# A change to a kernel

A Trainium2 kernel in raw Bass. Each change is traced through the code before it is run; then its result is given, and at the end why.

## The inputs

From the reference program:

~~~python
kernel_name = 'mk_adaln_d1_jaxref_r4_60af2d'
~~~

The reference program's inputs, by name, type and shape:

~~~text
L0_attn_x: float32 [4, 2048, 256]
L0_attn_Wq: float32 [256, 256]
L0_attn_Wk: float32 [256, 256]
L0_attn_Wv: float32 [256, 256]
L0_attn_Wo: float32 [256, 256]
L0_attn_bo: float32 [256]
L0_attn_proj: float32 [16, 64, 16]
L0_ffn_router_prob: float32 [4, 512, 4]
L0_ffn_norm_w: float32 [256]
L0_ffn_norm_b: float32 [256]
L0_ffn_q_w: float32 [256, 256]
L0_ffn_q_b: float32 [256]
L0_ffn_k_w: float32 [256, 256]
L0_ffn_k_b: float32 [256]
L0_ffn_v_w: float32 [256, 256]
L0_ffn_v_b: float32 [256]
L0_ffn_o_w: float32 [256, 256]
L0_ffn_o_b: float32 [256]
L0_c: float32 [4, 256]
L0_wmod: float32 [256, 1536]
~~~

## The kernel

This version passes the check below. Parts that the changes do not touch are left out, as marked.

~~~python
from contextlib import ExitStack
import concourse.bass as bass
from concourse import mybir
F32 = mybir.dt.float32
F32R = mybir.dt.float32r
ALU = mybir.AluOpType
ACT = mybir.ActivationFunctionType
AX = mybir.AxisListType
P = 128
CH = 512
TPC = CH // P
PARTS = ((0, 0), (0, 1), (1, 0))
HP = P // 2
# ... lines 14 to 16 left out
class Chain:
    def __init__(self, eng, sem):
        self.eng, self.sem, self.base, self.n, self.outer = eng, sem, 0, 0, []
    def __call__(self, ins):
        ins.then_inc(self.sem, 1)
        self.n += 1
        self.eng.wait_ge(self.sem, self.base + self.n)
    def enter(self, i, per):
        self.outer.append((self.base, self.n, per))
        self.base, self.n = self.base + self.n + i * per, 0
    def leave(self, trips):
        assert self.n == self.outer[-1][2], self.n
        self.base, n, per = self.outer.pop()
        self.n = n + per * trips
def adaln_block(nc, x, Wq, Wk, Wv, Wo, bo, proj, norm_w, norm_b, q_w, q_b, k_w, k_b, v_w, v_b, o_w, o_b,
                cond, wmod, out):
    B, T, D = x.shape
    NH, NM, DK = proj.shape
    H2N, EXPERTS = 8, 4
    DH = D // H2N
    KD = D // P
    NT, NC = T // P, T // CH
    GR = NH * NM // P
    assert NC == EXPERTS and NT == NC * TPC and KD == 2 and GR == 8
# ... lines 41 to 43 left out
    width = [D >> e for e in range(EXPERTS)]
    expert = (3, 1, 0, 2)
    slot_of = {e: s for s, e in enumerate(expert)}
    results = (3, 2, 1, 0)
    stages = [[(0, 3)]]
    stages += [[(h, c), (h + 1, c)] for h, c in ((0, 1), (0, 2), (2, 1), (0, 0), (2, 0), (4, 0), (6, 0))]
    units = [unit for stage in stages for unit in stage]
    assert sorted(units) == [(h, c) for h in range(H2N) for c in range(NC) if h * DH < width[c]]
    first_of = [units.index(stage[0]) for stage in stages]
# ... lines 53 to 55 left out
    MAXU = TPC * NC
    SLOTS = len(stages) * STEPS
# ... lines 58 to 62 left out
    LOOK, EARLY = 24, 4
    INSIDE = (NC - 1) * EARLY
    stream = [(0, i, kc) for kc in expert for i in range(TPC)]
    stream += [(u, i, kc) for u in range(1, NU) for i in range(TPC) for kc in range(NC)]
    last_of = {u: p for p, (u, _, _) in enumerate(stream)}
    RECIPROCALS = ((3, 54), (2, 56), (1, 58), (0, 60))
    OUT_SLOTS = {3: 58, 2: 60, 1: 62}
    PER_P = 17
    LAG = 4
    SETUP_BANK = (0, 1, 7, 2, 6, 7, 0, 1)
    PIECES = (1, 2, 3, 4, 5, 6, 7, 10, 12, 14, 16, 18)
    k_scr = nc.dram_tensor("k_scr", (2, D, T), F32, kind="Internal").ap()
    q_scr = nc.dram_tensor("q_scr", (2, D, T), F32, kind="Internal").ap()
    mod_scr = nc.dram_tensor("mod_scr", (B, 4 * D), F32, kind="Internal").ap()
    one_scr = nc.dram_tensor("one_scr", (KS6, T), F32, kind="Internal").ap()
    with ExitStack() as ctx:
        def sb(name, shape, dt=F32, stack=ctx):
            return stack.enter_context(nc.sbuf_tensor(name, shape, dt))
        def sem(name):
            return ctx.enter_context(nc.semaphore(name))
        X = sb("X", [P, NT, D])
        W1T = sb("W1T", [P, 2, KD, 2 * D], F32R)
        WvT = sb("WvT", [P, KD, D])
        WoT = sb("WoT", [P, KD, D])
        WoG, BOG = sb("WoG", [P, KD, D]), sb("BOG", [P, D])
        W2T = sb("W2T", [P, KD, 3 * D])
        OWT = sb("OWT", [P, KD, D])
        OWG = sb("OWG", [P, KD, D])
        PB = sb("PB", [P, 2, 2, CH], F32R)
        MODB = sb("MODB", [P, B, 4, D])
        MODC = sb("MODC", [P, 2, KD, B])
        BO, OBE = sb("BO", [P, D]), sb("OBE", [P, sum(width)])
        COLS = sb("COLS", [P, 5, KD])
        COLM = sb("COLM", [P, 2, 2])
        QBS = sb("QBS", [P, KD])
        ident = sb("ident", [P, P])
        ones = sb("ones", [P, DH])
        minus_half = sb("minus_half", [P, NT])
        STAT = sb("STAT", [P, NT, 6])
        MV = sb("MV", [P, NT, 2])
        VE = sb("VE", [P, NT])
        RSTD = sb("RSTD", [P, NT])
        NEGM, NMR = sb("NEGM", [P, NT]), sb("NMR", [P, NT])
        NW, DW = sb("NW", [P, GR, 32]), sb("DW", [P, GR, 32])
        s0 = ExitStack()
        WN = sb("WN", [P, 8, KD, D], stack=s0)
        PN = sb("PN", [P, GR, P], stack=s0)
        WM = sb("WM", [P, KD, 6 * D], stack=s0)
        CT = sb("CT", [P, KD, B], stack=s0)
        CE = sb("CE", [P, KD, B], stack=s0)
        SC = sb("SC", [P, KD, B], stack=s0)
        GS = sb("GS", [B, 2, 2, D], stack=s0)
        MR = sb("MR", [B, 4, D], stack=s0)
        OB, VBC = sb("OB", [P, D], stack=s0), sb("VBC", [P, KD, P], stack=s0)
        s0.close()
        s1 = ExitStack()
        QOP = sb("QOP", [97, QS6, CH], F32R, stack=s1)
        KOP = sb("KOP", [97, KS6, T], F32R, stack=s1)
        CS = sb("CS", [2 * DH, 2, CH], stack=s1)
        s1.close()
        PHIQ = sb("PHIQ", [P, GR, T])
        s2 = ExitStack()
        XH = sb("XH", [P, 2, D], stack=s2)
        HT = sb("HT", [P, KD, P], stack=s2)
        HTR = sb("HTR", [P, 2, KD, P], F32R, stack=s2)
        QK = sb("QK", [P, 2 * D], stack=s2)
        SQ = sb("SQ", [P, 2 * D], stack=s2)
        N2 = sb("N2", [P, 2, 2 * NH], stack=s2)
        QKT = sb("QKT", [P, 2, 4, P], F32R, stack=s2)
        MXK, MXQ = sb("MXK", [P, NH], stack=s2), sb("MXQ", [P, NH], stack=s2)
        XSK = sb("XSK", [P, NH * NM], stack=s2)
        PK = sb("PK", [P, 2, NH * NM], stack=s2)
        V1 = sb("V1", [P, 2, D], stack=s2)
        STAT1, MV1 = sb("STAT1", [P, 2, 6], stack=s2), sb("MV1", [P, 2, 2], stack=s2)
        VE1, RSTD1 = sb("VE1", [P, 2], stack=s2), sb("RSTD1", [P, 2], stack=s2)
# ... lines 138 to 143 stand in the diff
        TS1 = sb("TS1", [P, 2, 2, CH], stack=s5)
        s5.close()
        X2 = sb("X2", [P, TPC, D])
        XNT = sb("XNT", [P, KD, CH])
        QKS = sb("QKS", [P, 3, 2, CH], F32R)
        XSQ = sb("XSQ", [P, 2, NH * NM])
        MT = sb("MT", [P, 2, CH])
        MXP = sb("MXP", [P, 2, TPC, NC])
        MXN = sb("MXN", [P, 2, 32])
        MXT = sb("MXT", [P, 2, 32])
        s3 = ExitStack()
        NUM = sb("NUM", [P, NC + 1, CH], stack=s3)
        s3.close()
        DENS = sb("DENS", [P, CH])
        KVS = DENS[:].rearrange("p (a j n) -> p a j n", a=2, j=2)
        NUMS = sb("NUMS", [P, 2, CH])
        R = sb("R", [P, TPC, 2, 4, 2])
        RB = sb("RB", [P, TPC, 2, P])
        SUM = sb("SUM", [P, NC + 1, CH])
        PS = ctx.enter_context(nc.psum_tensor("PS", [P, 8, CH], F32))
        def bank(i, n=1):
            return PS[:, i:i + n, :].rearrange("p b n -> p (b n)")
        def out_ps(e):
            if e == 0:
                return bank(2, 2)
            return bank(0) if e == 1 else bank(1)[:, (0 if e == 2 else 4 * width[2]):][:, 0:TPC * width[e]]
        names = """wqk_in wv_in wr_in ct_in wma_in wmb_in modc mr_ok mod_st mod_in vec_in pj_in id0 id_ok nb0 mh_ok mk0
                   wT wT_sb pT pT_sb sig sc_ok mod mod_rows setup_ok
                   x_first x_rest ve1 rstd1 xh xT hT hT_hi hT_lo qk qkv qk_sb sq v_sb n2 qkT qkT_sb qkT_lo xwk xwq xk_sb xq_sb expk expq
                   phik kv n2_half kv_sb eqt kvT phiq gated xb kw_ok
                   den den_sb num num_sb denT rec rb rT mt yps x1
                   ve2 rs3 rstd2 ve3 nmr3 h2 x2 x2T xn_sb qp q_hi q_lo scr0 scr1 scr2 vp v2_sb vb_ok obm
                   q_in0 q_in1 q_in2 q_in3 q_in4 q_in5 kf0 kf1 kf2 kf3 k_in1 k_in2 k_in3 k_in4 k_in5 k_in6 k_in7
                   one_set one_st k_one am am_rd top top_ps top_sb mxt shift0 shift1 shift2 shift3 shift4 shift5
                   sc_b ex pv psum_t den2 cs_up c_out pool_own rcp at at_last base ops fin st0 st1 st2 st3 fin_n dve_own""".split()
        S = {n: sem(n) for n in names}
        q_in = [S[f"q_in{i}"] for i in range(QS6)]
        shift = [S[f"shift{i}"] for i in range(QS6)]
        block = ctx.enter_context(nc.Block())
        xv = x.rearrange("b (c t p) d -> p (b c) t d", p=P, t=TPC)
        ov = out.rearrange("b (c t p) d -> p (b c) t d", p=P, t=TPC)
        scr = [S[f"scr{i}"] for i in range(3)]
        st = [S[f"st{i}"] for i in range(NC)]
        def slot(s):
            return slice(s * TPC, (s + 1) * TPC)
        def blocks(s):
            n0 = 3 * s + (1 if s > slot_of[0] else 0)
            return [(n0 + t, t) for t in ((0, 1, 2, 3) if expert[s] == 0 else (0, 1, 2))]
        def max_bank(p):
            return p % 3
        def kinds(s):
            qk = [("q", s, n) for n, _ in blocks(s)]
            return [("x", s, h) for h in range(2)] + qk[:2] + [("v", s, 0)] + qk[2:] + [("v", s, 1)]
        def depth(s):
            return KD if expert[s] == 0 else 1
        order = [kind for s in range(NC) for kind in kinds(s)]
        place = {kind: i for i, kind in enumerate(order)}
        def ring(kind):
            return 5 + place[kind] % 3
        def freed(b, kind):
            if place[kind] < 3:
                return S["kw_ok"], 6 * (b + 1)
            what, s, i = order[place[kind] - 3]
            if what == "q":
                return S["q_lo"], NQ * b + i + 1
            if what == "v":
                return S["v2_sb"], 2 * (NC * b + s) + i + 1
            return S["xn_sb"], xns(b, s) + depth(s) * (i + 1)
        def xns(b, s):
            return 2 * ((NC + 1) * b + s + (1 if s > slot_of[0] else 0))
        def exps(b, p, n, w, q):
            return 2 * ((NU * b + first_of[p]) * STEPS + n * len(stages[p]) + w) + q + 1
        def score_bank(p, n, w, q):
            return 3 + (exps(0, p, n, w, q) - 1) % 3
        def sums(k):
            return (TS0, TS1)[k % PSUMS // 2][:, k % 2]
        def acc_rows(p):
            return DH * len(stages[p])
# ... lines 222 to 231 left out
        def wait_all(eng, *waits):
            for s_, value in waits:
                eng.wait_ge(s_, value)
        @block.sync
        def _(sp):
# ... lines 237 to 253 left out
            for n, src in enumerate((norm_w, norm_b, q_b, k_b, v_b)):
                sp.dma_start(COLS[:, n], src.rearrange("(k p) -> p k", p=P),
                             allow_slow_non_contiguous=True).then_inc(S["vec_in"], 16)
            for dst, src in ((OB, o_b), (BO, bo)):
                sp.dma_start(dst[:], src.rearrange("(a n) -> a n", a=1).broadcast_to([P, D])).then_inc(S["vec_in"], 16)
# ... lines 259 to 263 left out
            sp.dma_start(MODB[:].rearrange("p b m d -> p (b m d)"),
                         mod_scr.rearrange("(a b) n -> a (b n)", a=1).broadcast_to([P, B * 4 * D])).then_inc(S["mod_in"], 16)
            sp.wait_ge(S["one_set"], 1)
            for i in range(KS6):
                sp.dma_start(one_scr[i:i + 1, :].rearrange("o (p n) -> (o p) n", n=DH), ones[0:T // DH, :]
                             ).then_inc(S["one_st"], 16)
            sp.wait_ge(S["one_st"], 16 * KS6)
            def load_q(b, u):
                h, c = units[u]
                for r, half in ((0, 0), (32, 1), (64, 0)):
                    sp.dma_start(QOP[r:r + DH, u % QS6].bitcast(F32),
                                 q_scr[half, h * DH:(h + 1) * DH, c * CH:(c + 1) * CH]).then_inc(q_in[u % QS6], 16)
            def batch(b, last):
                for s in range(NC):
                    e = expert[s]
                    for n, t in blocks(s):
                        dst, j = (k_scr, t) if t < 2 else (q_scr, t - 2)
                        sp.wait_ge(S["q_lo"], NQ * b + n + 1)
                        if s > 0 and t == 0:
                            sp.wait_ge(S["num"], 2 * NC * (b + 1))
                            for r, half in ((0, 0), (32, 0), (64, 1)):
                                sp.dma_start(KOP[r:r + DH, 0, e * CH:(e + 1) * CH].bitcast(F32),
                                             QKS[0:DH, n % 3, half].bitcast(F32)).then_inc(S[f"kf{e}"], 16)
                        for half in range(2):
                            sp.dma_start(dst[half, j * P:(j + 1) * P, e * CH:(e + 1) * CH],
# ... lines 289 to 291 left out
                    if s == 0:
                        sp.wait_ge(S["num"], 2 * NC * (b + 1))
                        for r, half in ((0, 0), (32, 0), (64, 1)):
                            sp.dma_start(KOP[r:r + DH, 0, e * CH:(e + 1) * CH].bitcast(F32),
                                         k_scr[half, 0:DH, e * CH:(e + 1) * CH]).then_inc(S[f"kf{e}"], 16)
# ... lines 297 to 301 left out
                def load_k(h):
                    for r, half in ((0, 0), (32, 0), (64, 1)):
                        sp.dma_start(KOP[r:r + DH, h % KS6].bitcast(F32),
                                     k_scr[half, h * DH:(h + 1) * DH, :]).then_inc(S[f"k_in{h}"], 16)
                def load_shift(u):
                    sp.wait_ge(S["mxt"], (NU - 1) * b + u)
                    for g in range(4):
                        dst = QOP[96:97, u % QS6, :].bitcast(F32).rearrange("o (t g n) -> o t g n", t=TPC, g=4)[:, :, g]
                        sp.dma_start(dst, MXT[32 * g:32 * g + TPC, u % 2, :]).then_inc(shift[u % QS6], 16)
# ... lines 311 to 314 left out
                for p, stage in enumerate(stages):
# ... lines 316 to 318 left out
                    if p < len(stages) - 1:
# ... lines 320 to 326 left out
                for k, e in enumerate(results):
# ... lines 328 to 342 left out
        def _(pool):
# ... lines 344 to 347 left out
            g.affine_select(out=ident[:], in_=ident[:], compare_op=ALU.not_equal, fill=1.0, base=0,
# ... lines 349 to 370 left out
            def norms(b, t, par):
                wait_all(pool, (S["sq"], b * NT + t + 1))
                sq = SQ[:].rearrange("p (h d) -> p h d", d=DK)
                for i, w in enumerate((8, 4, 2)):
# ... lines 375 to 390 left out
            def gated_output(b):
# ... lines 392 to 394 left out
                g.tensor_tensor(WoG[:], WoT[:], gate.broadcast_to([P, KD, D]), ALU.mult).then_inc(S["gated"], 1)
                g.tensor_tensor(BOG[:], BO[:], gate.rearrange("p o d -> p (o d)"), ALU.mult).then_inc(S["gated"], 1)
            def with_bias(b, t):
                wait_all(pool, (S["gated"], 2 * (b + 1)))
                g.tensor_tensor(X[:, t], X[:, t], BOG[:], ALU.add).then_inc(S["xb"], 1)
            def batch(b):
                def tile(t, par, at):
                    n = b * NT + t
                    if at >= 2:
                        wait_all(pool, (S["kv"], n - 1))
                    wait_all(pool, (S["expk"], n + 1))
                    g.tensor_scalar(PK[:, par], XSK[:], FAVOR_EPS, PHI, ALU.add, ALU.mult).then_inc(S["phik"], 1)
                    if at < NT - 1:
                        norms(b, t + 1, 1 - par)
                    if at < NT - 2:
                        low_h(b, t + 2)
                    if at == LAG:
                        gated_output(b)
                    if at >= LAG:
                        with_bias(b, t - LAG)
                    if at < NT - 3:
                        rsqrt_tile(b, t + 3, 1 - par)
                        first_norm(b, t + 3, 1 - par, at + 3)
                over_tiles(tile)
                for t in range(NT - LAG, NT):
                    with_bias(b, t)
                def halves(s, h):
                    return slice(s * TPC + 2 * h, s * TPC + 2 * h + 2)
                def deviations(s, h):
                    cols, n = halves(s, h), 2 * (NC * b + s) + h + 1
                    wait_all(pool, (S["ve2"], n))
                    g.tensor_tensor(RSTD[:, cols], VE[:, cols], minus_half[:, cols], ALU.pow).then_inc(S["rstd2"], 1)
                def deviations_again(s, h):
                    cols, n = halves(s, h), 2 * (NC * b + s) + h + 1
                    wait_all(pool, (S["ve3"], 2 * n))
                    g.tensor_tensor(RSTD[:, cols], VE[:, cols], minus_half[:, cols], ALU.pow).then_inc(S["rs3"], 1)
                    wait_all(pool, (S["rs3"], n))
                    g.tensor_tensor(NMR[:, cols], NEGM[:, cols], RSTD[:, cols], ALU.mult).then_inc(S["nmr3"], 1)
                for s in range(NC):
                    deviations(s, 0)
                    deviations(s, 1)
                    deviations_again(s, 0)
                    deviations_again(s, 1)
                own_g = Chain(pool, S["pool_own"])
                own_g.enter(b, PER_P)
                gate = MODB[:, bass.ds(b, 1), 3, :]
                own_g(g.tensor_tensor(OWG[:], OWT[:], gate.broadcast_to([P, KD, D]), ALU.mult))
                def output_base(e, step, t0, t1):
                    m = width[e]
                    some = slice(slot_of[e] * TPC + t0, slot_of[e] * TPC + t1)
                    if step == 0:
                        own_g(g.tensor_tensor(Hh[:, some, 0:m], Hh[:, some, 0:m], OBE[:, sum(width[:e]):sum(width[:e + 1])]
                                              .rearrange("p (o d) -> p o d", o=1).broadcast_to([P, t1 - t0, m]), ALU.add))
                    elif step == 1:
                        own_g(g.tensor_tensor(Hh[:, some], Hh[:, some], gate.broadcast_to([P, t1 - t0, D]), ALU.mult))
                    else:
                        g.tensor_tensor(X[:, some], X[:, some], Hh[:, some], ALU.add).then_inc(S["base"], 1)
                for e in results[:2]:
                    wait_all(pool, (S["x2"], NT * b + TPC * (slot_of[e] + 1)))
                    for h in range(2):
                        for step in range(3):
                            output_base(e, step, 2 * h, 2 * h + 2)
                pieces = [(e, step, 2 * h) for e in results[2:] for h in range(2) for step in range(3)]
                for k in range(SLOTS):
                    stage = stages[k // STEPS]
                    if k == 0:
                        pool.wait_ge(*stored(b, NQ - 2))
                    pool.wait_ge(S["ex"], exps(b, k // STEPS, k % STEPS, len(stage) - 1, 1))
                    if k >= PSUMS:
                        pool.wait_ge(S["den2"], SLOTS // 2 * b + (k - PSUMS) // 2 + 1)
                    pair = PR[:, k % 2, 0:len(stage)]
                    g.tensor_tensor(sums(k)[:, 0:len(stage)], pair[:, :, 0], pair[:, :, 1], ALU.add
                                    ).then_inc(S["psum_t"], 1)
                    if k in PIECES:
                        e, step, t0 = pieces[PIECES.index(k)]
                        output_base(e, step, t0, t0 + 2)
# ... lines 471 to 477 stand in the diff
            for b in range(B):
                prelude(b)
                batch(b)
        @block.scalar
        def _(act):
            a = nc.scalar
            act.wait_ge(S["nb0"], 1)
            for h0 in (0, 1, 2, 3, 8, 9, 10, 11):
                r, c = h0 % 2 * NM, (h0 // 8 * 4 + h0 % 4) * DK
                act.dma_start(PN[r:r + NM, h0 // 2:h0 // 2 + 3:2, c:c + DK],
                              proj[h0:h0 + 5:4].rearrange("b m d -> m b d")).then_inc(S["pj_in"], 16)
            act.wait_ge(S["ct_in"], 16 * KD)
            a.activation(CE[:], CT[:], ACT.Exp, scale=-1.0).then_inc(S["sig"], 1)
            act.wait_ge(S["modc"], 1)
            def modulated(b, t, at):
                n = b * NT + t
                waits = [(S["xT"], n + 1)]
                if at >= 1:
                    waits.append((S["qkv"], n))
                wait_all(act, *waits)
                for k in range(KD):
                    a.activation(HT[:, k], bank(5)[:, D + k * P:D + (k + 1) * P], ACT.Identity,
                                 bias=MODC[:, 0, k, bass.ds(b, 1)], scale=MODC[:, 1, k, bass.ds(b, 1)]
                                 ).then_inc(S["hT"], 1)
                    a.activation(HTR[:, 0, k], bank(5)[:, D + k * P:D + (k + 1) * P], ACT.Identity,
                                 bias=MODC[:, 0, k, bass.ds(b, 1)], scale=MODC[:, 1, k, bass.ds(b, 1)]
                                 ).then_inc(S["hT_hi"], 1)
            def project(b, t, at):
                n = b * NT + t
                act.wait_ge(S["qk"], n + 1)
                if at >= 1:
                    act.wait_ge(S["qkT"], n)
                a.activation(QK[:], bank(4), ACT.Copy).then_inc(S["qk_sb"], 1)
            def squares(b, t, at):
                n = b * NT + t
                if at >= 1:
                    act.wait_ge(S["n2"], n)
                act.wait_ge(S["qk_sb"], n + 1)
                a.activation(SQ[:], QK[:], ACT.Square).then_inc(S["sq"], 1)
            def transposed(b, t, at):
                n = b * NT + t
                act.wait_ge(S["qkT"], n + 1)
                if at >= 1:
                    act.wait_ge(S["xwq"], n)
                a.activation(QKT[:, 0].rearrange("p a n -> p (a n)"), bank(4), ACT.Copy).then_inc(S["qkT_sb"], 1)
            def values_out(b, t, par, at):
                n = b * NT + t
                act.wait_ge(S["qkv"], n + 1)
                if at >= 2:
                    act.wait_ge(S["kv"], n - 1)
                a.activation(V1[:, par], bank(5)[:, 0:D], ACT.Copy).then_inc(S["v_sb"], 1)
            def query_features(b, t, half, at_bank=6):
                if b + t + half == 0:
                    act.wait_ge(S["setup_ok"], 1)
                    act.wait_ge(S["mod_st"], 16)
                wait_all(act, (S["eqt"], 2 * (b * NT + t) + half + 1))
                a.activation(PHIQ[:, half * 4:half * 4 + 4, bass.ds(t * P, P)],
                             bank(at_bank).rearrange("p (g n) -> p g n", g=4), ACT.Copy, bias=FAVOR_EPS * PHI,
                             scale=PHI).then_inc(S["phiq"], 1)
            def prelude(b):
                modulated(b, 0, 0)
                project(b, 0, 0)
                squares(b, 0, 0)
                transposed(b, 0, 0)
                values_out(b, 0, 0, 0)
                modulated(b, 1, 1)
            def batch(b):
                def tile(t, par, at):
                    n = b * NT + t
                    if at < NT - 1:
                        project(b, t + 1, at + 1)
                    act.wait_ge(S["xk_sb"], n + 1)
                    a.activation(XSK[:], XSK[:], ACT.Exp).then_inc(S["expk"], 1)
                    if at < NT - 1:
                        squares(b, t + 1, at + 1)
# ... lines 553 to 576 left out
                def spread(s, h):
# ... lines 578 to 583 left out
                    a.activation(RB[:, two].rearrange("p i j (g d) -> p (i j g) d", d=DK),
                                 src.broadcast_to([P, 4 * 2 * 4, DK]), ACT.Copy).then_inc(S["rb"], 1)
                def centred(s, h):
# ... lines 587 to 590 left out
                    for i in (2 * h, 2 * h + 1):
                        t = s * TPC + i
                        a.activation(X2[:, i, 0:m], Hh[:, t, 0:m], ACT.Identity, bias=NMR[:, t:t + 1],
# ... lines 594 to 605 left out
                def second_values(s, h):
                    act.wait_ge(S["vp"], 2 * (NC * b + s) + h + 1)
                    t = expert[s] * TPC + 2 * h
# ... lines 609 to 645 left out
                def upper_rows(p):
                    rows = acc_rows(p)
                    act.wait_ge(S["pv"], SLOTS * b + STEPS * (p + 1))
                    if p >= 1:
                        act.wait_ge(S["fin_n"], len(stages) * b + p)
                    a.activation(CS[0:rows, 0], PS[2 * DH:2 * DH + rows, 6, :], ACT.Copy).then_inc(S["cs_up"], 1)
                    act.wait_ge(S["den2"], SLOTS // 2 * b + STEPS // 2 * (p + 1))
                    if p >= 1:
                        act.wait_ge(S["c_out"], len(stages) * b + p)
                    a.activation(CS[0:rows, 1], PS[2 * DH:2 * DH + rows, 7, :], ACT.Copy).then_inc(S["cs_up"], 1)
                act.wait_ge(S["top_ps"], b + 1)
                a.activation(QOP[96:97, 0, :], PS[96:97, 7, :], ACT.Copy).then_inc(S["top_sb"], 1)
                for k in range(SLOTS):
# ... lines 659 to 664 left out
                    for w in range(len(stages[p])):
# ... lines 666 to 671 left out
                upper_rows(len(stages) - 1)
# ... lines 673 to 675 left out
        def finish(dve, v, b, p, j):
            h, c = stages[p][0]
            z = NC if h >= 4 else c
            r, rows = h % 4 * DH, acc_rows(p)
            dve.wait_ge(S["cs_up"], 2 * (len(stages) * b + p) + j + 1)
            dst = (NUM, SUM)[j]
            v.tensor_tensor(dst[r:r + rows, z], PS[0:rows, 6 + j, :], CS[0:rows, j], ALU.add
                            ).then_inc(S[("fin_n", "c_out")[j]], 1)
        @block.vector
        def _(dve):
            v = nc.vector
            own = Chain(dve, S["dve_own"])
            dve.wait_ge(S["sig"], 1)
            own(v.tensor_scalar_add(CE[:], CE[:], 1.0))
            own(v.reciprocal(SC[:], CE[:]))
            v.tensor_tensor(SC[:], SC[:], CT[:], ALU.mult).then_inc(S["sc_ok"], 1)
            def scores_weight(w):
                dve.wait_ge(S["wT"], w + 1)
                src = bank(w).rearrange("p (k n) -> p k n", k=KD)
                for k in range(KD):
# ... lines 696 to 698 left out
                    for j in range(2):
                        own(v.tensor_scalar(hi[:, j], sk[:, j], QS, None, ALU.mult))
# ... lines 701 to 704 left out
                        else:
                            own(low)
# ... lines 707 to 712 left out
            def first_set_up():
                scores_weight(0)
                scores_weight(1)
                for j in range(2):
                    dve.wait_ge(S["pT"], j + 1)
                    own(v.tensor_copy(PB[:, 0, j], bank(2 + j)))
                    own(v.tensor_tensor(PB[:, 1, j], bank(2 + j), PB[:, 0, j].bitcast(F32), ALU.subtract))
                dve.wait_ge(S["mod"], 1)
                fm = bank(6)[:, 0:2 * KD * B].rearrange("p (m k b) -> p m k b", m=2, k=KD)
                own(v.tensor_copy(MODC[:, 0], fm[:, 0]))
                v.tensor_scalar(MODC[:, 1], fm[:, 1], 1.0, None, ALU.add).then_inc(S["modc"], 1)
                weight(2)
            def second_set_up():
                dve.wait_ge(S["vec_in"], 16 * 7)
                for k in range(KD):
                    v.tensor_copy(VBC[:, k], COLS[:, 4, k:k + 1].broadcast_to([P, P])).then_inc(S["vb_ok"], 1)
                dve.wait_ge(S["mod_rows"], 1)
                own(v.tensor_copy(MR[:].rearrange("b m d -> b (m d)"), PS[0:B, 0:2].rearrange("b q n -> b (q n)")))
                own(v.tensor_scalar(MR[:, 2], MR[:, 2], 1.0, None, ALU.add))
                gate, t0, t1 = MR[:, 0:4:3], GS[:, 0], GS[:, 1]
                own(v.tensor_scalar(t0, gate, 0.0, 2.0, ALU.is_ge, ALU.mult))
                own(v.tensor_scalar(t0, t0, -1.0, None, ALU.add))
                own(v.scalar_tensor_tensor(t1, gate, -1.0, gate, ALU.mult, ALU.max))
# ... lines 736 to 738 left out
            def third_set_up():
# ... lines 740 to 742 left out
                for e in (2, 3):
                    own(v.tensor_copy(COLM[0:width[e], e - 2], COLS[0:width[e], 0:2, 0]))
                own(v.tensor_scalar(QBS[:], COLS[:, 2], SCALE, None, ALU.mult))
                own(v.memset(NW[:], 0.0))
                own(v.memset(DW[:], 0.0))
                dve.wait_ge(S["obm"], 1)
                for e in range(EXPERTS):
                    o, m = sum(width[:e]), width[e]
                    own(v.tensor_tensor(OBE[:, o:o + m], bank(3)[:, o:o + m], OB[:, 0:m], ALU.add))
# ... lines 752 to 754 left out
            def statistics(tiles, srcs, signal, negated=False):
                for t, src in zip(tiles, srcs):
                    v.bn_stats(STAT[:, t], src).then_inc(S["dve_own"], 1)
                    own.n += 1
                wait_all(dve, (S["dve_own"], own.base + own.n))
                for t in tiles:
                    v.bn_aggr(MV[:, t], STAT[:, t]).then_inc(S["dve_own"], 1)
                    own.n += 1
                dve.wait_ge(S["dve_own"], own.base + own.n)
# ... lines 764 to 767 left out
            def mark(ins):
                ins.then_inc(S["dve_own"], 1)
                own.n += 1
                return own.base + own.n
# ... lines 772 to 799 left out
            def shifted(src, mx, dst, counted, signal):
                dve.wait_ge(S["dve_own"], counted)
                v.tensor_tensor(heads(dst), heads(src),
                                mx[:].rearrange("p (h o) -> p h o", o=1).broadcast_to([P, NH, NM]),
                                ALU.subtract).then_inc(signal, 1)
            def batch(b):
# ... lines 806 to 840 left out
                own(v.memset(MXN[:], 0.0))
                def maxima(p0, p1):
                    for p in range(p0, min(p1, NU * MAXU)):
# ... lines 844 to 847 left out
                        if p == last_of[u]:
                            dve.wait_ge(S["am_rd"], NU * MAXU * b + p + 1)
                            if u == 0:
                                v.tensor_reduce(MXN[:, 0, 0:TPC], MXP[:, 0], AX.X, ALU.max, negate=True
# ... lines 852 to 855 left out
                            own(v.tensor_reduce(MXN[:, u % 2, 0:TPC], MXP[:, u % 2], AX.X, ALU.max, negate=True))
# ... lines 857 to 859 left out
                def halves(s, h):
                    return range(s * TPC + 2 * h, s * TPC + 2 * h + 2)
                def reciprocals(s):
# ... lines 863 to 866 left out
                    for j in range(2):
                        v_ins = v.tensor_scalar(R[:, :, j], bank(0).rearrange("p (i q n) -> p i q n", i=TPC, q=4)
                                                [:, :, :, 2 * j:2 * j + 2], FAVOR_EPS, None, ALU.add)
                        counted = mark(v_ins)
                    dve.wait_ge(S["dve_own"], counted)
                    v.reciprocal(R[:], R[:]).then_inc(S["rec"], 1)
                def merged(s, h):
                    g, cols = NC * b + s, slice(2 * P * h, 2 * P * (h + 1))
                    dve.wait_ge(S["rT"], 2 * g + h + 1)
                    dve.wait_ge(S["num_sb"], 2 * g + 2)
                    if s > 0:
                        dve.wait_ge(S["yps"], 2 * (g - 1) + h + 1)
                    v.tensor_tensor(MT[:, :, cols], bank(1 + h).rearrange("p (j n) -> p j n", j=2), NUMS[:, :, cols],
                                    ALU.mult).then_inc(S["mt"], 1)
                def residual(s, h):
                    g, two = NC * b + s, slice(s * TPC + 2 * h, s * TPC + 2 * h + 2)
                    if s == 0 and h == 0:
                        dve.wait_ge(S["xb"], NT * (b + 1))
                    dve.wait_ge(S["yps"], 2 * g + h + 1)
                    v.tensor_tensor(X[:, two], bank(3 + h).rearrange("p (t d) -> p t d", t=2), X[:, two], ALU.add
                                    ).then_inc(S["x1"], 1)
                def statistics_of_x(s, h):
                    dve.wait_ge(S["x1"], 2 * (NC * b + s) + h + 1)
                    statistics(halves(s, h), [X[:, t] for t in halves(s, h)], "ve2")
                def modulated(s, h):
                    if b + s + h == 0:
                        dve.wait_ge(S["mod_in"], 16)
                    dve.wait_ge(S["rstd2"], 2 * (NC * b + s) + h + 1)
                    counted = [mark(v.scalar_tensor_tensor(Hh[:, t], X[:, t], MV[:, t, 0:1], MODB[:, b, 2, :],
                                                           ALU.subtract, ALU.mult)) for t in halves(s, h)]
                    for t, count in zip(halves(s, h), counted):
                        dve.wait_ge(S["dve_own"], count)
                        v.scalar_tensor_tensor(Hh[:, t], Hh[:, t], RSTD[:, t:t + 1], MODB[:, b, 1, :], ALU.mult,
                                               ALU.add).then_inc(S["h2"], 1)
                def statistics_of_h(s, h):
                    dve.wait_ge(S["h2"], TPC * (NC * b + s) + 2 * h + 2)
                    statistics(halves(s, h), [Hh[:, t] for t in halves(s, h)], "ve3", negated=True)
                def low_parts(s, some):
                    for n, t in some:
                        dve.wait_ge(S["q_hi"], NQ * b + n + 1)
                        v.scalar_tensor_tensor(QKS[:, n % 3, 1], bank(ring(("q", s, n))), qk_bias(t),
                                               QKS[:, n % 3, 0].bitcast(F32), ALU.add, ALU.subtract
                                               ).then_inc(S["q_lo"], 1)
                for it in range(NC + 3):
                    first, second, third = it < NC, 0 <= it - 1 < NC, 0 <= it - 2 < NC
                    if it >= 4:
                        maxima((it - 4) * EARLY, (it - 3) * EARLY)
                    if first:
                        reciprocals(it)
                    if second:
                        modulated(it - 1, 1)
                    if third:
                        low_parts(it - 2, blocks(it - 2)[:2])
                    if first:
                        merged(it, 0)
                    if second:
                        statistics_of_h(it - 1, 0)
                    if first:
                        merged(it, 1)
                    if second:
                        statistics_of_h(it - 1, 1)
                    if first:
                        residual(it, 0)
                    if third:
                        low_parts(it - 2, blocks(it - 2)[2:])
                    if first:
                        statistics_of_x(it, 0)
                        residual(it, 1)
                        statistics_of_x(it, 1)
                        modulated(it, 0)
                maxima((NC - 1) * EARLY, LOOK)
                for k in range(SLOTS):
                    p0 = LOOK + k * 4
                    if k % STEPS == 1 and k > STEPS:
                        p = k // STEPS - 1
                        maxima(p0, p0 + 1)
                        finish(dve, v, b, p, 0)
                        maxima(p0 + 1, p0 + 2)
                        finish(dve, v, b, p, 1)
# ... lines 946 to 963 stand in the diff
                src = out_ps(e).rearrange("p (t d) -> p t d", t=TPC)
                dve.wait_ge(S["ops"], b * NC + k + 1)
                dve.wait_ge(S["base"], 2 * (b * NC + k + 1))
                v.tensor_tensor(X[:, slot(s), 0:m], src, X[:, slot(s), 0:m], ALU.add).then_inc(S["fin"], 1)
            def begin(b):
                dve.wait_ge(S["x_first"], 16 * (b + 1))
                first_statistics(b, 0, 0)
                first_statistics(b, 1, 1)
            def begun(b):
                low_qk(b, 0)
            def tail(b, following):
                if following is not None:
                    begin(following)
                finish(dve, v, b, len(stages) - 1, 0)
                if following is not None:
                    first_statistics(following, 2, 0)
# ... lines 980 to 987 stand in the diff
                result(b, NC - 1)
                wait_all(dve, (S["fin"], NC * (b + 1)))
                if following is not None:
                    begun(following)
            begin(0)
            first_set_up()
            first_statistics(0, 2, 0)
            second_set_up()
            begun(0)
            third_set_up()
            for b in range(B):
                batch(b)
                tail(b, b + 1 if b < B - 1 else None)
        @block.tensor
        def _(pe):
            mm, tr = nc.tensor.matmul, nc.tensor.transpose
            pe.wait_ge(S["id_ok"], 1)
            def weight_transposes(w):
                for k in range(KD):
                    for e in range(KD):
                        last = tr(bank(SETUP_BANK[w])[:, k * D + e * P:k * D + (e + 1) * P], WN[:, w, e, k * P:(k + 1) * P],
                                  ident[:])
                last.then_inc(S["wT"], 1)
            def first_set_up():
                pe.wait_ge(S["wqk_in"], 32)
                weight_transposes(0)
                weight_transposes(1)
                pe.wait_ge(S["pj_in"], 8 * 16)
                for j in range(2):
                    for q in range(4):
                        last = tr(bank(2 + j)[:, q * P:(q + 1) * P], PN[:, q // 2 * 4 + 2 * j + q % 2], ident[:])
                    last.then_inc(S["pT"], 1)
                pe.wait_ge(S["wma_in"], 16)
                pe.wait_ge(S["sc_ok"], 1)
                for m in range(2):
                    for e in range(KD):
                        o = (m * KD + e) * B
                        for k in range(KD):
                            last = mm(bank(6)[:, o:o + B], WM[:, k, m * D + e * P:m * D + (e + 1) * P], SC[:, k],
                                      start=k == 0, stop=k == KD - 1)
                last.then_inc(S["mod"], 1)
                pe.wait_ge(S["wv_in"], 16)
                weight_transposes(2)
            def modulation_rows():
                pe.wait_ge(S["wmb_in"], 16)
                pe.wait_ge(S["wT_sb"], 2)
                for q in range(2):
                    for k in range(KD):
                        last = mm(PS[0:B, q, :], SC[:, k], WM[:, k, (q + 1) * CH:(q + 2) * CH], start=k == 0, stop=k == KD - 1)
                last.then_inc(S["mod_rows"], 1)
            def second_set_up():
                pe.wait_ge(S["wr_in"], 16 * 5)
                pe.wait_ge(S["modc"], 1)
                weight_transposes(3)
                weight_transposes(4)
                pe.wait_ge(S["wT_sb"], 3)
                weight_transposes(5)
            def third_set_up():
                pe.wait_ge(S["mr_ok"], 1)
                weight_transposes(6)
                weight_transposes(7)
                pe.wait_ge(S["wT_sb"], 8)
                pe.wait_ge(S["vb_ok"], KD)
                for e in range(EXPERTS):
                    o, m = sum(width[:e]), width[e]
                    ks, rows = range(KD if e == 0 else 1), min(width[e], P)
                    for k in ks:
                        last = mm(bank(3)[:, o:o + m], VBC[0:rows, k], OWT[0:rows, k, 0:m], start=k == 0,
                                  stop=k == len(ks) - 1)
                last.then_inc(S["obm"], 1)
            def x_transposes(b, t, par, at):
                n = b * NT + t
                pe.wait_ge(S["xh"], n + 1)
                if at >= 1:
                    pe.wait_ge(S["v_sb"], n)
# ... lines 1063 to 1065 left out
            def project(b, t, at):
# ... lines 1067 to 1070 left out
                for m, (x_, w_) in enumerate(PARTS):
# ... lines 1072 to 1096 left out
            def feature_scores(n, at, base, o, ready, free):
                if at >= 1:
                    pe.wait_ge(S[free], n)
                for j in range(2):
                    for m, (x_, w_) in enumerate(PARTS):
                        for r in range(2):
                            rows = slice(HP * r, HP * r + HP)
                            last = mm(bank(base + r)[:, 2 * P * j:2 * P * (j + 1)], QKT[rows, x_, 2 * j + o],
                                      PB[rows, w_, j, 2 * P * r:2 * P * (r + 1)], start=m == 0,
# ... lines 1106 to 1118 left out
            def batch(b, following):
# ... lines 1120 to 1149 left out
                def maxima(p0, p1):
                    for p in range(p0, min(p1, NU * MAXU)):
# ... lines 1152 to 1163 left out
                        mm(bank(max_bank(p)), QOP[0:96, u % QS6, i * P:(i + 1) * P],
                           KOP[0:96, h % KS6, kc * CH:(kc + 1) * CH], start=True, stop=True
                           ).then_inc(S["am"], 1)
                def sums_of(s):
                    if s > 0:
                        pe.wait_ge(S["rec"], NC * b + s)
                    pe.wait_ge(S["phiq"], 2 * (NT * b + TPC * (s + 1)))
                    for j in range(2):
                        for q in range(4):
                            last = mm(bank(0)[32 * q:32 * q + 32, :], DW[:, 4 * j + q],
                                      PHIQ[:, 4 * j + q, s * CH:(s + 1) * CH], start=j == 0, stop=j == 1,
                                      tile_position=(0, 32 * q))
                    last.then_inc(S["den"], 1)
                def numerators(s, j):
                    if s > 0:
                        pe.wait_ge(S["mt"], 2 * (NC * b + s - 1) + j + 1)
                    for q in range(4):
                        last = mm(bank(1 + j)[32 * q:32 * q + 32, :], NW[:, 4 * j + q],
                                  PHIQ[:, 4 * j + q, s * CH:(s + 1) * CH], start=True, stop=True,
                                  tile_position=(0, 32 * q))
                    last.then_inc(S["num"], 1)
                def sums_turned(s):
                    pe.wait_ge(S["den_sb"], NC * b + s + 1)
                    for i in range(TPC):
# ... lines 1188 to 1210 left out
                def second_transposes(s, h):
                    pe.wait_ge(S["x2"], TPC * (NC * b + s) + 2 * h + 2)
# ... lines 1213 to 1264 left out
                def output(k):
                    e = results[k]
                    m = width[e]
                    pe.wait_ge(S["at"], len(RECIPROCALS) * b + [z for z, _ in RECIPROCALS].index(e) + 1)
                    rows = min(m, P)
# ... lines 1270 to 1272 left out
                    for i in range(TPC):
                        o = out_ps(e)[:, i * m:(i + 1) * m]
                        last = mm(o, NUM[0:rows, e, i * P:(i + 1) * P],
                                  OWG[0:rows, 0, 0:m], start=True, stop=True)
# ... lines 1277 to 1287 left out
                def values(k):
                    p, n = k // STEPS, k % STEPS
                    if n == 0 and p > 0:
                        pe.wait_ge(S["fin_n"], len(stages) * b + p)
                    pe.wait_ge(S["ex"], exps(b, p, n, len(stages[p]) - 1, 1))
                    for q in range(2):
                        for w, (h, _) in enumerate(stages[p]):
                            r = 64 * q + 32 * w
                            last = mm(PS[r:r + DH, 6, :], V2[:, 2 * n + q, h * DH:(h + 1) * DH], PR[:, k % 2, w, q],
                                      start=n == 0, stop=n == STEPS - 1, tile_position=(0, r))
                    last.then_inc(S["pv"], 1)
                def denominators(m):
                    p, n = 2 * m // STEPS, 2 * m % STEPS
                    pe.wait_ge(S["psum_t"], SLOTS * b + 2 * m + 2)
                    if n == 0 and p > 0:
                        pe.wait_ge(S["c_out"], len(stages) * b + p)
                    for q in range(2):
                        for w in range(len(stages[p])):
                            r = 64 * q + 32 * w
                            last = mm(PS[r:r + DH, 7, :], ones[:], sums(2 * m + q)[:, w], start=n == 0,
# ... lines 1308 to 1313 left out
                for i in range(TPC):
# ... lines 1315 to 1319 left out
                for k in range(SLOTS):
                    p0 = LOOK + 4 * k
                    for i in range(4):
                        maxima(p0 + i, p0 + i + 1)
                        if i // 2 < len(stages[k // STEPS]):
# ... lines 1325 to 1329 left out
                    for i, e in enumerate(results[:-1]):
# ... lines 1331 to 1334 left out
                def last_output(i):
# ... lines 1336 to 1338 left out
                    pe.wait_ge(S["at_last"], TPC * b + i + 1)
                    return mm(o, NUM[:, NC, tok], OWG[:, 1], start=False, stop=True)
                pe.wait_ge(S["ex"], 2 * NU * STEPS * (b + 1))
                pe.wait_ge(S["at"], len(RECIPROCALS) * (b + 1))
# ... lines 1343 to 1348 left out
                for i in range(1, TPC):
# ... lines 1350 to 1385 left out
~~~

## The check

Each version is built for the chip and then run in the instruction-level simulator with its race detector on. The run must end, and the outputs must be finite and agree with the reference within bounds. A version can fail by a data race, a semaphore race, a deadlock, NaN or inf, wrong values, a read of memory that it has not written, or a refusal by the build. The simulator fills memory that was never written with NaN and refuses most reads of bytes that still belong to an earlier tile. The race detector takes semaphore waits and drains, with what follows from them, as order. Queue order serves between TensorE's matmuls and transposes, except in the row-tile case below; on another engine it does not order a compute instruction's write after an earlier compute instruction's read, whatever the distance. It also counts as data races, when nothing orders them, two engines on one PSUM bank and 32-partition quadrant, reads included; two matmuls from different row tiles of one tiling mode into one bank and quadrant; and two Pool instructions in which different Q7 cores both read or both write the same 16 partitions, the cores being counted from each operand's start partition. A wait on an engine's compute instruction covers its earlier compute instructions. Most reads of SBUF or PSUM bytes last written under another tensor's name are refused, padding included.

## Change 1, to the kernel above

~~~diff
--- before.py
+++ after.py
@@ -138,6 +138,8 @@
         s2.close()
         V2 = sb("V2", [P, KT, D])
         Hh = sb("Hh", [P, NT, D])
+        TURN = Hh[:, NT - TPC:NT - TPC + 2].rearrange("p t d -> p (t d)")
+        ONE = Hh[:, NT - 1, 0:CH // DH]
         s5 = ExitStack()
         PR = sb("PR", [P, 2, 2, 2, CH], stack=s5)
         TS0 = sb("TS0", [P, 2, 2, CH], stack=s5)
@@ -471,7 +473,7 @@
                     for i, (z, at) in enumerate(RECIPROCALS):
                         if k == at + 1:
                             rows = min(width[z], P)
-                            wait_all(pool, (S["rcp"], TPC * (len(RECIPROCALS) * b + i + 1)))
+                            wait_all(pool, (S["rcp"], len(RECIPROCALS) * b + i + 1))
                             g.tensor_tensor(NUM[0:rows, z], NUM[0:rows, z], SUM[0:rows, z], ALU.mult
                                             ).then_inc(S["at"], 1)
                 own_g.leave(B)
@@ -946,18 +948,23 @@
                         maxima(p0 + 2, p0 + 4)
                     else:
                         maxima(p0, p0 + 4)
-                    for z, at in RECIPROCALS:
-                        if k in (at, at + 1):
-                            if k == at:
-                                dve.wait_ge(S["c_out"], len(stages) * b + len(stages) - 2)
-                            for q in (2 * (k - at), 2 * (k - at) + 1):
-                                divide_part(z, q).then_inc(S["rcp"], 1)
+                    for i, (z, at) in enumerate(RECIPROCALS):
+                        if k == at:
+                            dve.wait_ge(S["c_out"], len(stages) * b + len(stages) - 2)
+                            dve.wait_ge(S["base"], 2 * NC * (b + 1))
+                            if i > 0:
+                                dve.wait_ge(S["rcp"], len(RECIPROCALS) * b + i)
+                            sums_divided(z).then_inc(S["rcp"], 1)
                     for i, e in enumerate(results[:-1]):
                         if k == OUT_SLOTS[e]:
                             result(b, i)
-            def divide_part(z, q):
-                part = SUM[0:min(width[z], P) if z < NC else P, z, q * P:(q + 1) * P]
-                return v.reciprocal(part, part)
+            def sums_divided(z):
+                rows = min(width[z], P) if z < NC else P
+                own(v.transpose(TURN[0:rows], SUM[0:rows, z]))
+                own(v.reciprocal(ONE[0:rows], TURN[0:rows].rearrange("p (n k) -> p n k", k=DH)[:, :, 0]))
+                own(v.tensor_copy(TURN[0:rows].rearrange("p (n k) -> p n k", k=DH),
+                                  ONE[0:rows].rearrange("p (n o) -> p n o", o=1).broadcast_to([rows, CH // DH, DH])))
+                return v.transpose(SUM[0:rows, z], TURN[0:rows])
             def result(b, k):
                 e = results[k]
                 s, m = slot_of[e], width[e]
@@ -980,8 +987,9 @@
                 finish(dve, v, b, len(stages) - 1, 1)
                 dve.wait_ge(S["c_out"], len(stages) * (b + 1))
                 dve.wait_ge(S["fin_n"], len(stages) * (b + 1))
+                dve.wait_ge(S["rcp"], len(RECIPROCALS) * (b + 1))
+                own(sums_divided(NC))
                 for q in range(TPC):
-                    own(divide_part(NC, q))
                     part = slice(q * P, (q + 1) * P)
                     v.tensor_tensor(NUM[:, NC, part], NUM[:, NC, part], SUM[:, NC, part], ALU.mult
                                     ).then_inc(S["at_last"], 1)
~~~

### Trace

1. Hunks in order.
 - Allocation: `TURN` is a view of Hh tiles NT-4 and NT-3 flattened to 512 columns; `ONE` is 16 columns of Hh tile NT-1. No new storage.
 - Pool: the wait on `rcp` changes from 4 counts per reciprocal to 1.
 - DVE slot loop: the two-slot, four-part divide becomes one `sums_divided(z)` at `k == at`, with added waits on `base` and `rcp`.
 - `divide_part` is replaced by `sums_divided`: transpose, reciprocal, broadcast copy, transpose back.
 - Tail: a wait on `rcp`, then one `own(sums_divided(NC))` in place of four `own(divide_part(NC, q))`.

2. Shapes. The printed lines give `KD == 2` so D = 256, DH = 32, CH // DH = 16, NC = 4, TPC = 4, NT = 16. Slots 54 to 62 and eight stages agree with STEPS = 8 and SLOTS = 64. TURN is Hh[:, 12:14], two adjacent tiles of 1024 bytes, so the flattening is one contiguous run of 512 floats. ONE is Hh[:, 15, 0:16]. The two do not overlap, and both belong to slot 3, which holds expert 2.

3. Is the arithmetic still a reciprocal of every sum? The page on VectorE in the Trainium skill says its transpose works on independent 32×32 blocks and leaves each block in its grid place. So TURN[32B+p, 32n+k] = SUM[32B+k, 32n+p]. The reciprocal then reads only k = 0, which is right only if the 32 rows of a block are equal. SUM comes from `finish(..., 1)`, bank 7 plus CS[.., 1], and bank 7 is filled with `ones[:]` as the stationary operand, 32 columns wide per head. All 32 output rows of a head are therefore the same key sum. Heads start at r = h % 4 * 32, on block boundaries. After the copy, TURN[32B+p, 32n+k] = 1/s(32n+p) for each k, and the second transpose puts 1/s(32n+p) in SUM[32B+k, 32n+p]. Values agree with the former ones.

4. Rows. z = 3 uses 32 rows, z = 2 uses 64, and z = 1, 0 and NC use 128: whole multiples of 32. Stages write them: z = 3 by stage 0, z = 2 by stage 2 (heads 0, 1), z = 1 by stages 1 and 3, z = 0 by stages 4 and 5, NC by stages 6 and 7. No row is read unwritten. All operands are fp32 in SBUF with one tensor input, so the two-input quadrant hazard does not arise.

5. Are the sums ready at `k == at`? `finish` for stage p is issued at k = 8(p+1)+1: stage 0 at 9, stage 5 at 49, stage 6 at 57. The first division, at 54, waits `c_out` >= 8b+6, which stages 0 to 5 of this batch supply. That covers z = 3, 2, 1 and 0. Stage 6's finish at 57 writes only plane NC, and the count it adds cannot be needed by a wait for 6. No block there.

6. Who else touches Hh tiles 12 to 15 before TURN is written? DVE writes them in `modulated`, and `bn_stats` reads them. ACT reads them in `centred`. Pool reads and writes them in `output_base`. The new line is `dve.wait_ge(S["base"], 2 * NC * (b + 1))`. Each expert adds 2 to `base` (step 2, h = 0 and 1), so one batch adds 8, and the wait for 8(b+1) means every Pool base instruction of the batch.
 For ACT: Pool waits `x2` >= 16b + 4(3+1) = 16b+16 before it touches expert 2, so all ACT reads precede those Pool instructions, and through `base` precede DVE's. The earlier `bn_stats` reads come before `ve3`, which Pool waits on. All three orders are closed by that chain.

7. Could the `base` wait hang? `PIECES` has 12 entries, the last at k = 18, matching two experts × two halves × three steps. Pool's slot 18 needs `ex` for slot 18 and early `den2` counts. DVE waits at slot 54, having issued the maxima and finishes that those slots need. `result` already asked for up to 6 of the 8 near there. No cycle.

8. Counts on `rcp`. DVE adds one each at k = 54, 56, 58 and 60: after i divisions it is 4b+i. Pool at 55 waits 4b+1, at 57 waits 4b+2, at 61 waits 4b+4. DVE's own waits for i = 1, 2, 3 are for 4b+1, 4b+2, 4b+3, all raised by instructions issued earlier on that queue. The tail waits 4(b+1). Plane NC does not raise `rcp`; it goes through `own`. The increment moves one slot earlier, so Pool cannot be starved by it.

9. Hazards inside `sums_divided`. The DVE queue alone does not make a same-engine read after write safe, by the VectorE page. The first three instructions are each passed to `own`, which increments `dve_own` and waits for the new total. So transpose → reciprocal → copy → transpose is ordered, including the copy overwriting TURN after the reciprocal read it, and the last transpose overwriting SUM after the first read it. The final transpose is outside `own` but carries `rcp`. The next call's write of TURN waits on exactly that count (i > 0), and the tail call waits 4(b+1). The tail's final transpose is wrapped by `own(...)`, so the four products read finished data.

10. Does the tail collide with the next batch? In `tail`, `begin(following)` runs first, and the other engines may start the next prelude in the s2 tensors, whose bytes V2 and Hh reuse. In bytes from the start of s2: XH 2048, HT 1024, HTR 2048, QK 2048, SQ 2048 give 9216. With NH = 16 and NM = 64 (proj indices run to 15, NH·NM = 1024), N2 256, QKT 4096, MXK and MXQ 128, XSK 4096, PK 8192, V1 2048 give 28032. STAT1, MV1, VE1 and RSTD1 add 80, ending at 28112.
 V2 has tiles 0 to 15 (2n+q, n < 8), so 16384 bytes, and Hh starts there. Tile 12 is at 16384 + 12288 = 28672, 560 bytes past the end of s2; ONE is at 31744. Padding the few small tensors to 64 bytes still stays below 28672. The s5 tensors and X2 begin after Hh ends at 32768. So prelude writes do not reach TURN or ONE.

11. Next batch. `modulated` writes Hh whole before anything reads it, and the tail's last TURN read has been waited for through `own`. Pool's next `finish`-side accesses of SUM are unchanged.

12. Chain totals. DVE's `own` is one running Python count over unrolled batches; in the printed lines it has no `enter` with a fixed size. Pool's `PER_P` is 1 + 16 = 17 and is untouched. DVE lines 806 to 840 are left out and nothing is assumed of them.

13. Weighing. No fault was found. The riskiest access is TURN in the tail, written while the next batch's prelude may run over s2; the layout closes it, since tile 12 lies past s2's end. The riskiest within a batch is TURN over expert 2's Hh, closed by the wait on `base`. The forecast is that the version passes, with some doubt left for the wide transpose and the unseen lines.

Verdict before the run: it passes the check (chance of passing: 87 in 100).

### Result

The version passed the check. It also gave the right result on a Trainium2 chip.

## Why change 1 passed

A near version failed with a data race:

~~~text
RaceCondition: Single-core race (core 0)
WRITE(Hh) without proper synchronization with prior op READ(Hh) which is DVE instruction #663, but this WRITE is only synchronized with DVE instructions through #662.
Prior Instruction I-9809 : DVE StreamTranspose wait:S[dve_own]>=237 out=[dt.float32@SUM_set+1536:[[2560, 32], [1, 512]]] in=[dt.float32@Hh_set+3072:[[4096, 32], [1, 512]]]  update:S[rcp]++1
Current Instruction I-9812 : DVE StreamTranspose wait:S[base]>=8 out=[dt.float32@Hh_set+3072:[[4096, 64], [1, 512]]] in=[dt.float32@SUM_set+1024:[[2560, 64], [1, 512]]]  update:S[dve_own]++1
~~~

From that version to this one:

~~~diff
--- before.py
+++ after.py
@@ -949,8 +949,10 @@
                     else:
                         maxima(p0, p0 + 4)
-                    for z, at in RECIPROCALS:
+                    for i, (z, at) in enumerate(RECIPROCALS):
                         if k == at:
                             dve.wait_ge(S["c_out"], len(stages) * b + len(stages) - 2)
                             dve.wait_ge(S["base"], 2 * NC * (b + 1))
+                            if i > 0:
+                                dve.wait_ge(S["rcp"], len(RECIPROCALS) * b + i)
                             sums_divided(z).then_inc(S["rcp"], 1)
                     for i, e in enumerate(results[:-1]):
@@ -986,4 +988,5 @@
                 dve.wait_ge(S["c_out"], len(stages) * (b + 1))
                 dve.wait_ge(S["fin_n"], len(stages) * (b + 1))
+                dve.wait_ge(S["rcp"], len(RECIPROCALS) * (b + 1))
                 own(sums_divided(NC))
                 for q in range(TPC):
~~~

`TURN` is one scratch area in Hh, reused by every `sums_divided`. The delicate place is between two divisions. The last transpose reads `TURN`, is not passed to `own`, and carries only `rcp`; the next division begins by writing `TURN`.

The near version had no wait on that read there. Its message names that pair in batch 0. The prior transpose reads 32 rows of Hh at 3072 (tile 12), writes SUM at 1536 (plane 3) and updates `rcp`. The current one writes 64 rows of the same Hh from SUM at 1024 (plane 2), waits only `base` for 8, and is ordered through DVE instruction #662, not the reader, #663.

The deciding rule is the check's: on engines other than TensorE, queue order does not order a compute instruction's write after an earlier compute instruction's read. The added `dve.wait_ge(S["rcp"], len(RECIPROCALS) * b + i)` waits for exactly that reader: 1, 2 and 3 in batch 0, at slots 56, 58 and 60. No printed line between the divisions covers it: the maxima have run out by slot 54 (24 + 4·54 = 240 = 15·16), and the `c_out` wait asks only for six stages.

Other users of these Hh tiles are ordered by the `base` wait for 8 per batch. Whether the missing wait would harm a chip was not run.

The trace in hindsight. The forecast was right. Step 9 decided it: it found that "The final transpose is outside `own` but carries `rcp`" and closed the reuse with the `i > 0` wait, the pair in the near version's message.

Step 11 is false in "Pool's next `finish`-side accesses of SUM are unchanged": `finish` is issued by DVE, and Pool's product reading SUM has a changed `rcp` wait, one count per division instead of four.

Step 10's sums recount correctly (28112 against 28672), but the 16 key tiles rest partly on left-out lines, as does the `x2` increment in step 6. The result settles step 13's doubt about the wide transpose: it built, and the values were right in the simulator and on the chip.

To carry over. When a DVE helper that reuses one scratch buffer leaves its last read outside the chain of waits, check that the next call's first write is ordered after that read, by a wait on the count that read raises or by other waits or drains from which its completion follows. Queue order does not serve for this in the race detector.
